# A change to a kernel

A Trainium2 kernel in raw Bass. Each change is traced through the code before it is run; then its result is given, and at the end why.

## The inputs

From the reference program:

~~~python
kernel_name = 'mk_gnn_resnorm_d4_gnn_r64_ef5f40'
~~~

The reference program's inputs, by name, type and shape:

~~~text
x: float32 [50000, 256]
src: int32 [12500]
dst: int32 [12500]
edge_attr_8: float32 [12500, 8]
edge_weight: float32 [12500]
L0_gnn_eps: float32 [1]
L0_gnn_W1: float32 [256, 256]
L0_gnn_b1: float32 [256]
L0_gnn_g1: float32 [256]
L0_gnn_be1: float32 [256]
L0_gnn_W2: float32 [256, 256]
L0_gnn_b2: float32 [256]
L0_gnn_g2: float32 [256]
L0_gnn_be2: float32 [256]
L1_gnn_W: float32 [4, 256, 64]
L1_gnn_a: float32 [4, 1, 128]
L2_gnn_Wq: float32 [256, 256]
L2_gnn_Wk: float32 [256, 256]
L2_gnn_Wv: float32 [256, 256]
L2_gnn_Wo: float32 [256, 256]
L3_gnn_W: float32 [256, 256]
L3_gnn_att_src: float32 [4, 64]
L3_gnn_att_dst: float32 [4, 64]
L3_gnn_bias: float32 [256]
~~~

## The kernel

This version passes the check below. Parts that the changes do not touch are left out, as marked.

~~~python
from contextlib import ExitStack
import concourse.bass as bass
import concourse.mybir as mybir
import numpy as np
F32 = mybir.dt.float32
I32 = mybir.dt.int32
BF16 = mybir.dt.bfloat16
ALU = mybir.AluOpType
ACT = mybir.ActivationFunctionType
X = mybir.AxisListType.X
N, F, E = 50000, 256, 12500
P = 125
T = E // P
CH = 4 * P
NCH = N // CH
KH = F // 128
EPS = 1e-5
ALPHA = 0.2
H1, C1 = 4, 64
H2, C2 = 8, 32
BIG = 3.0e38
TINY = 1.0e-37
# ... lines 23 to 26 left out
    def __init__(self, eng, u):
        self.eng, self.u, self.known = eng, u, {}
    def value(self, scale, offset=0):
# ... lines 30 to 40 left out
class Chain:
    def __init__(self, eng, sem, base=0):
        self.eng, self.sem, self.base, self.n = eng, sem, base, 0
    def step(self, ins):
        self.go(ins)
        self.done()
    def go(self, ins):
        ins.then_inc(self.sem, 1)
        self.n += 1
    def done(self):
        self.eng.wait_ge(self.sem, self.base + self.n)
def stages(eng, steps, tiles=100, total=None):
    total = tiles if total is None else total
# ... lines 54 to 56 left out
        for k, step in enumerate(steps):
# ... lines 58 to 62 left out
        uses = {}
# ... lines 64 to 71 left out
def each_tile(eng, body, tiles=100, total=None):
    stages(eng, [body], tiles, total)
def two_stages(eng, first, second, tiles=100, total=None):
# ... lines 75 to 77 left out
class Phase:
    def __init__(self, nc, name):
        self.nc, self.name = nc, name
        self.ctx = ExitStack()
        self.sems = []
    def sb(self, name, shape, dt=F32):
        return self.ctx.enter_context(self.nc.sbuf_tensor(f"{self.name}_{name}", shape, dt))
    def ps(self, name, shape, dt=F32):
        return self.ctx.enter_context(self.nc.psum_tensor(f"{self.name}_{name}", shape, dt))
    def sem(self, name):
        s = self.nc.alloc_semaphore(f"{self.name}_{name}")
        self.sems.append(s)
        return s
# ... lines 91 to 100 left out
    def __init__(self, ph, pool, rows):
        self.pool, self.bound, self.started = pool, pool.to_reg(rows - 1), ph.sem("started")
# ... lines 103 to 112 left out
    ph = Phase(nc, "setup")
    s_dma, s_g, s_g2, s_v = ph.sem("dma"), ph.sem("masks"), ph.sem("iota"), ph.sem("steps")
    s_w = ph.sem("wrow")
# ... lines 116 to 186 left out
            ch.step(dve.tensor_scalar(env["bias_all"][:, :], env["bias_all"][:, :], 1.0, None, ALU.add))
            ch.step(dve.memset(env["one3"][:, :], 1.0))
            ch.step(dve.tensor_copy(rest[:, :], env["bias_all"][0:3, :]))
# ... lines 190 to 202 left out
    ph = Phase(nc, "hist")
    hot = ph.sb("hot", [P, 2, 2, 2, 256], BF16)
    count = ph.sb("count", [128, 2, 2, 256])
    incl = ph.sb("incl", [128, 2, 2, 256])
    tot = ph.sb("tot", [128, 4])
# ... lines 208 to 210 left out
    acc = ph.ps("acc", [128, 2, 512])
    off = ph.ps("off", [128, 512])
    s_hot, s_used = ph.pair("hot"), ph.pair("used")
    s_v, s_all, s_tot, s_off, s_one = ph.sem("steps"), ph.sem("counted"), ph.sem("totals"), ph.sem("offsets"), ph.sem("ones")
# ... lines 215 to 275 left out
    ph = Phase(nc, "rank")
# ... lines 277 to 289 left out
    rows = ph.ps("rows", [128, 4, 128])
# ... lines 291 to 295 left out
        ph.sem(n) for n in ("hot", "keyb", "table", "hotT", "counted", "transposed", "looked", "same_before", "found",
                            "place", "xc", "gram", "seed", "ones"))
# ... lines 298 to 437 left out
    ph = Phase(nc, "seg")
    nxt = ph.sb("next", [P, 2, 2])
    lead = ph.sb("lead", [P, T + 1])
# ... lines 441 to 444 left out
    rows = ph.ps("rows", [128, 2, 128])
    s_dma, s_v, s_m, s_t, s_n = ph.sem("loads"), ph.sem("steps"), ph.sem("minus"), ph.sem("rows"), ph.sem("first")
# ... lines 447 to 462 left out
                ch.step(dve.tensor_tensor(meta["same"][:, 1:T], k[:, 1:T], k[:, 0:T - 1], ALU.is_equal))
                ch.step(dve.tensor_scalar(lead[:, 0:T], k, k[:, 0:1], None, ALU.is_equal))
                ch.step(dve.memset(lead[:, T:T + 1], 0.0))
                ch.step(dve.tensor_tensor(meta["lead_end"][:, :], lead[:, 0:T], lead[:, 1:T + 1], ALU.subtract))
# ... lines 467 to 485 left out
                ch.step(dve.scalar_tensor_tensor(out=env["meta"][key]["carry"][:, :], in0=rows[0:P, key, 0:P], scalar=k[:, T - 1:T],
                                                 in1=env["after"][0:P, 0:P], op0=ALU.is_equal, op1=ALU.mult))
# ... lines 488 to 494 left out
def gin_edges(nc, env, d):
    ph = Phase(nc, "gin")
    meta, rec, gram, carry = env["meta"][0], env["srec"][0], env["gram"], env["meta"][0]["carry"]
    gix = ph.sb("gix", [P, 2, 2], I32)
    wix = ph.sb("wix", [P, 2], I32)
    xd, xs = ph.sb("xd", [P, 2, F]), ph.sb("xs", [P, 2, F])
    msg, hs = ph.sb("msg", [P, 2, F]), ph.sb("hs", [P, 2, F])
    acc, lead = ph.sb("acc", [P, 2, F]), ph.sb("lead", [P, F])
    am, both, hrow = ph.sb("am", [P, 2, F]), ph.sb("both", [P, 2, F + 4]), ph.sb("hrow", [P, 2, F])
    cps = ph.ps("carried", [P, 512])
    s_ix, s_wx, s_d, s_s = ph.pair("index"), ph.pair("write_index"), ph.pair("dst_rows"), ph.pair("src_rows")
    s_msg, s_hs, s_v, s_out = ph.pair("message"), ph.pair("scaled"), ph.pair("steps"), ph.pair("rows_ready")
    s_gr, s_sc = ph.pair("gram"), ph.pair("scattered")
    s_init, s_c = ph.sem("init"), ph.sem("carried")
    K = 5
    with nc.Block() as block:
# ... lines 511 to 550 left out
        def _(dve):
# ... lines 552 to 567 left out
                ch.step(dve.scalar_tensor_tensor(out=acc[:, s, :], in0=acc[:, 1 - s, :], scalar=meta["same"][:, col(t)],
                                                 in1=msg[:, s, :], op0=ALU.mult, op1=ALU.add))
                ch.step(dve.scalar_tensor_tensor(out=lead[:, :], in0=acc[:, s, :], scalar=meta["lead_end"][:, col(t)],
                                                 in1=lead[:, :], op0=ALU.mult, op1=ALU.add))
                rows_of(ch, acc[:, s, :], t, s, use)
            each_tile(dve, tile)
            last = Use(dve, T // 2)
# ... lines 575 to 590 left out
def rsqrt(act, ch, out, tmp, in_):
    ch.step(act.activation(tmp, in_, ACT.Ln))
    ch.step(act.activation(out, tmp, ACT.Exp, scale=-0.5))
def moments(nc, env):
    ph = Phase(nc, "mom")
# ... lines 596 to 599 left out
    s_v, s_z, s_q, s_a, s_w = ph.sem("steps"), ph.sem("z"), ph.sem("sums"), ph.sem("rsqrt"), ph.sem("var")
# ... lines 601 to 648 left out
class At:
    def __init__(self, turn, unroll, a):
        self.turn, self.unroll, self.a = turn, unroll, a
    def count(self, per=1, plus=0):
        if isinstance(self.turn, int):
            return per * (self.turn * self.unroll + self.a) + plus
        return self.turn * (per * self.unroll) + (per * self.a + plus)
    def slot(self, ring):
        return self.a % ring
    def uses(self, ring, per=1, plus=0):
        if isinstance(self.turn, int):
            return per * ((self.turn * self.unroll + self.a) // ring) + plus
        return self.turn * (per * self.unroll // ring) + (per * (self.a // ring) + plus)
# ... lines 662 to 665 left out
    def is_lead(self):
        return isinstance(self.turn, int) and self.turn * self.unroll + self.a == T
def wait(eng, sem, value):
    if not (isinstance(value, int) and value <= 0):
        eng.wait_ge(sem, value)
RING = 4
def run_stages(eng, steps, total, tiles=100, unroll=RING, behind=4):
    most = max(lag for lag, _ in steps)
    head = unroll * -(-(most + behind) // unroll)
    for t in range(head):
        for lag, step in steps:
            if 0 <= t - lag < total:
                step(At(0, unroll, t - lag))
    with eng.Fori(head // unroll, tiles // unroll) as turn:
# ... lines 680 to 686 stand in the diff
def bn_rows(dve, ch, hold, stats, mv, rows):
    groups = rows.shape[1]
    for j in range(groups):
        ch.go(dve.bn_stats(stats[:, j, :], rows[:, j, :]))
    ch.done()
    dve.sem_inc(hold, 1)
# ... lines 693 to 695 left out
def mlp(nc, env):
    ph = Phase(nc, "mlp")
# ... lines 698 to 701 left out
    stats = ph.sb("stats", [128, KH, NCH, 6])
    mv = ph.sb("mv", [128, KH, 2])
    cols = ph.sb("cols", [128, 12, KH])
    tp, y1, y2 = ph.ps("tp", [128, 2, KH, 512]), ph.ps("y1", [128, KH, 512]), ph.ps("y2", [128, KH, 512])
    s_h, s_o = ph.pair("h"), ph.pair("y2_stored")
    s_t, s_hT, s_1, s_r, s_2, s_y, s_st = (ph.sem(n) for n in ("transposed", "hT", "y1", "r", "y2", "y2_copied", "stats"))
    s_v, s_a, s_w = ph.sem("steps"), ph.sem("rsqrt"), ph.sem("var")
    w1, w2, aff = env["w1"], env["w2"], env["affine"]
    h_v = env["H"].rearrange("(c p j) f -> c p j f", p=P, j=4)
    with nc.Block() as block:
        @block.sync
        def _(sp):
            def load(at):
# ... lines 715 to 727 left out
        def _(pe):
            def turn(at):
# ... lines 730 to 756 left out
        def _(act):
# ... lines 758 to 764 left out
            def relu(at):
                s = at.slot(2)
                wait(act, s_2, at.count(KH, -KH))
                for m in range(KH):
                    act.wait_ge(s_1, at.count(KH, m + 1))
                    act.activation(r[:, s, m, :], y1[:, m, 0:CH], ACT.Relu, bias=aff[:, 1, m:m + 1],
                                   scale=aff[:, 0, m:m + 1]).then_inc(s_r, 1)
# ... lines 772 to 799 left out
def nodes(nc, env, d):
    ph = Phase(nc, "nodes")
    J, HC, LONG = 2, CH // 2, 2 * RING
# ... lines 803 to 805 left out
    x3 = ph.sb("x3", [P, LONG, J, F])
    x3T, ex = ph.sb("x3T", [128, RING, KH, HC]), ph.sb("exp", [P, RING, J, F])
    el, v, out = ph.sb("elu", [P, RING, J, F]), ph.sb("v", [P, RING, J, F]), ph.sb("out", [P, RING, J, F])
    st, mv = ph.sb("stats", [P, RING, J, 6]), ph.sb("mv", [P, RING, J, 2])
    q, lnq, r, nm = (ph.sb(n, [P, RING, 3, J]) for n in ("q", "lnq", "r", "nm"))
# ... lines 811 to 814 left out
    (s_z, s_zp, s_u, s_q, s_r, s_nm, s_x1, s_x2, s_x3, s_t3, s_c3, s_xp, s_ex, s_el, s_v, s_q2, s_r2, s_out) = (
        ph.sem(n) for n in ("z", "zp", "u", "q", "r", "nm", "x1", "x2", "x3", "x3T", "x3T_copied", "xp", "exp", "elu", "v", "q2", "r2", "out"))
    c_a, c_b, c_ra, c_rb, s_hold, s_hold_p = (ph.sem(n) for n in ("steps_a", "steps_b", "rsqrt_a", "rsqrt_b", "hold", "hold_pool"))
    aff, w_self = env["affine"], env["w_self"]
    x_v, x1_v, x2_v, out_v = (a.rearrange("(c p j) f -> c p j f", p=P, j=4) for a in (d["x"], env["X1"], env["X2"], d["out"]))
    tiles = 2 * NCH
# ... lines 821 to 944 left out
            def elus(at):
                s, b = at.slot(RING), at.slot(2)
                dve.wait_ge(s_ex, at.count(1, 1))
                wait(dve, s_v, at.count(1, 1 - RING))
                dve.scalar_tensor_tensor(out=el[:, s, :, :].rearrange("p j f -> p (j f)"), in0=ex[:, s, :, :].rearrange("p j f -> p (j f)"),
                                         scalar=1.0, in1=xp[:, b, :, :].rearrange("p j f -> p (j f)"), op0=ALU.min, op1=ALU.max).then_inc(s_el, 1)
# ... lines 951 to 977 left out
            def add(at):
                s = at.slot(RING)
                pool.wait_ge(s_el, at.count(1, 1))
                pool.wait_ge(s_x3, at.count(J, J))
                wait(pool, s_out, at.count(J, J - J * RING))
                pool.tensor_tensor(v[:, s, :, :], el[:, s, :, :], x3[:, at.slot(LONG), :, :], ALU.add).then_inc(s_v, 1)
            run_stages(pool, [(10, add), (5, first_two)], tiles, tiles, LONG, LONG)
    ph.end()
def gat_edges(nc, env, d):
    ph = Phase(nc, "gat")
    meta, carry = env["meta"][0], env["meta"][0]["carry"]
    w, ws, w_self = env["w_gat"], env["w_gat_s"], env["w_self"]
    HW = F + 2 * H1
    gix, wix = ph.sb("gix", [P, RING, 2], I32), ph.sb("wix", [P, RING], I32)
    xd, xs = ph.sb("xd", [P, RING, F]), ph.sb("xs", [P, RING, F])
    xT = ph.sb("xT", [128, RING, 4, P])
    low, hg, msg = ph.sb("low", [P, RING, HW]), ph.sb("hg", [P, RING, HW]), ph.sb("msg", [P, RING, F + H1])
    sc = ph.sb("scores", [P, RING, 4, H1])
    acc, lead = ph.sb("acc", [P, RING, F + H1]), ph.sb("lead", [P, F + H1])
    den, rr = ph.sb("den", [P, RING, H1]), ph.sb("rr", [P, RING, H1])
    hn, g, e1, e2 = (ph.sb(n, [P, RING, F]) for n in ("hn", "g", "e1", "e2"))
    elu, u, x2, x3 = (ph.sb(n, [P, RING, F]) for n in ("elu", "u", "x2", "x3"))
    st, mv, q, lnq, r, nm = (ph.sb(n, [P, RING, k]) for n, k in (("st", 6), ("mv", 2), ("q", 2), ("lnq", 2), ("r", 2), ("nm", 2)))
    x3T = ph.sb("x3T", [128, RING, KH, P])
    t1, ex, el, v, out = (ph.sb(n, [P, RING, F]) for n in ("t1", "ex", "el", "v", "out"))
    neg = ph.sb("neg", [P, RING, 1])
    st3, mv3, q3, lnq3, r3, nm3 = (ph.sb(n, [P, RING, k]) for n, k in (("st3", 6), ("mv3", 2), ("q3", 1), ("lnq3", 1), ("r3", 1), ("nm3", 1)))
    tp, hp = ph.ps("tp", [128, 2, 4, 128]), ph.ps("hp", [P, 2, 512])
    tp3, xp, cps = ph.ps("tp3", [128, 4, 128]), ph.ps("xp", [P, 2, 512]), ph.ps("cps", [P, 512])
# ... lines 1007 to 1011 left out
     s_ex, s_t1, s_v, s_q3, s_out) = (ph.sem(n) for n in names)
    c1, c2, c3, c4, c5, ca, cb = (ph.sem(f"steps{k}") for k in range(7))
    s_init, s_c, s_hold = ph.sem("init"), ph.sem("carried"), ph.sem("hold")
    with nc.Block() as block:
# ... lines 1016 to 1107 left out
            def elus(at):
                s = at.slot(RING)
                act.wait_ge(s_g, at.count(1, 1))
                wait(act, s_u, at.count(1, 1 - RING))
                act.activation(e1[:, s, :], g[:, s, :], ACT.Exp).then_inc(s_e1, 1)
                act.wait_ge(s_e1, at.count(1, 1))
                act.activation(e2[:, s, :], e1[:, s, :], ACT.Exp, bias=env["minus1"][0:P, :]).then_inc(s_e2, 1)
# ... lines 1115 to 1142 left out
        def _(dve):
# ... lines 1144 to 1185 left out
            def residual(at):
                s = at.slot(RING)
                ch = Chain(dve, c4, at.count(6))
                dve.wait_ge(s_e2, at.count(1, 1))
                dve.wait_ge(s_s[s], at.uses(RING, 16, 16))
                ch.step(dve.scalar_tensor_tensor(out=elu[:, s, :], in0=hn[:, s, :], scalar=0.0, in1=e2[:, s, :],
                                                 op0=ALU.max, op1=ALU.add))
                wait(dve, s_x2, at.count(1, 1 - RING))
                wait(dve, s_x3, at.count(1, 1 - RING))
                ch.step(dve.scalar_tensor_tensor(out=u[:, s, :], in0=elu[:, s, :], scalar=-1.0, in1=xs[:, s, :],
                                                 op0=ALU.add, op1=ALU.add))
                dve.sem_inc(s_u, 1)
                ch.step(dve.bn_stats(st[:, s, :], u[:, s, :]))
                dve.sem_inc(s_hold, 1)
                ch.step(dve.bn_aggr(mv[:, s, :], st[:, s, :]))
                wait(dve, s_r, at.count(1, 1 - RING))
                ch.step(dve.tensor_scalar(q[:, s, 0:1], mv[:, s, 1:2], EPS, None, ALU.add))
                ch.step(dve.tensor_scalar(q[:, s, 1:2], mv[:, s, 1:2], 1.0 + EPS, EPS * EPS, ALU.mult, ALU.add))
                dve.sem_inc(s_q, 1)
            def norms(at):
                s = at.slot(RING)
                dve.wait_ge(s_r, at.count(1, 1))
                wait(dve, s_w2[s], at.uses(RING, 16))
                dve.tensor_scalar(x2[:, s, :], u[:, s, :], mv[:, s, 0:1], r[:, s, 0:1], ALU.subtract, ALU.mult).then_inc(s_x2, 1)
                wait(dve, s_w3[s], at.uses(RING, 16))
                wait(dve, s_v, at.count(1, 1 - RING))
                wait(dve, s_t3, at.count(1, 1 - RING))
                dve.tensor_scalar(x3[:, s, :], u[:, s, :], mv[:, s, 0:1], r[:, s, 1:2], ALU.subtract, ALU.mult).then_inc(s_x3, 1)
            def biased(at):
                s, b = at.slot(RING), at.slot(2)
                dve.wait_ge(s_xp, at.count(1, 1))
                wait(dve, s_ex, at.count(1, 1 - RING))
                dve.tensor_tensor(t1[:, s, :], xp[:, b, 0:F], env["bias_all"][0:P, :], ALU.add).then_inc(s_t1, 1)
            def last(at):
                s = at.slot(RING)
                ch = Chain(dve, c5, at.count(6))
                dve.wait_ge(s_ex, at.count(1, 1))
                dve.wait_ge(s_t1, at.count(1, 1))
                ch.step(dve.scalar_tensor_tensor(out=el[:, s, :], in0=ex[:, s, :], scalar=1.0, in1=t1[:, s, :], op0=ALU.min, op1=ALU.max))
                wait(dve, s_out, at.count(1, 1 - RING))
                ch.step(dve.tensor_tensor(v[:, s, :], el[:, s, :], x3[:, s, :], ALU.add))
                dve.sem_inc(s_v, 1)
                ch.step(dve.bn_stats(st3[:, s, :], v[:, s, :]))
                dve.sem_inc(s_hold, 1)
                ch.step(dve.bn_aggr(mv3[:, s, :], st3[:, s, :]))
                wait(dve, s_out, at.count(1, 1 - RING))
                ch.step(dve.tensor_scalar(neg[:, s, :], mv3[:, s, 0:1], -1.0, None, ALU.mult))
                ch.step(dve.tensor_scalar(q3[:, s, :], mv3[:, s, 1:2], EPS, None, ALU.add))
                dve.sem_inc(s_q3, 1)
            run_stages(dve, [(8, last), (7, biased), (5, norms), (4, residual), (2, sums), (1, score)], T + 1)
    ph.end()
def segment_max(nc, env, name, value, most, heads):
# ... lines 1238 to 1246 left out
    rows = ph.ps("rows", [P, 2 * heads + 4, 128])
    s_v, s_ends, s_rows = ph.sem("steps"), ph.sem("ends"), ph.sem("rows")
    with nc.Block() as block:
        @block.vector
        def _(dve):
# ... lines 1252 to 1266 left out
            dve.sem_inc(s_ends, 1)
            dve.wait_ge(s_rows, 1)
# ... lines 1269 to 1276 left out
                ch.step(dve.tensor_tensor(most[:, t, :], most[:, t, :], full[:, mine, :], ALU.max))
            spread(most)
        @block.tensor
        def _(pe):
            pe.wait_ge(s_ends, 1)
            for n in range(2 * heads + 2):
# ... lines 1283 to 1293 stand in the diff
    gix = ph.sb("gix", [P, RING, 2], I32)
    xd, xs = ph.sb("xd", [P, RING, F]), ph.sb("xs", [P, RING, F])
    xT = ph.sb("xT", [128, RING, 4, P])
    qs, prod, dot = ph.sb("qs", [P, RING, F]), ph.sb("prod", [P, RING, F]), ph.sb("dot", [P, RING, H2])
    tp, kq, vp = ph.ps("tp", [128, 2, 4, 128]), ph.ps("kq", [P, 2, 512]), ph.ps("vp", [P, 2, 512])
    s_d, s_s, s_o = ([ph.sem(f"{n}{k}") for k in range(RING)] for n in ("dst_rows", "src_rows", "kept"))
    s_ix, s_t, s_xT, s_p, s_qs, s_V, s_dot, c1 = (ph.sem(n) for n in ("index", "transposed", "xT", "projected", "q", "v", "scored", "steps"))
    w_kv, w_q = env["w_kv"], env["w_q"]
    with nc.Block() as block:
        @block.gpsimd
        def _(pool):
            dram = Rows(ph, pool, N)
            def fetch(at):
                s = at.slot(RING)
                wait(pool, s_t, at.count(1, 1 - RING))
                wait(pool, s_o[s], at.uses(RING, 32))
# ... lines 1310 to 1347 left out
        def _(act):
# ... lines 1349 to 1353 left out
            def copy_out(at):
# ... lines 1355 to 1357 left out
                act.mul(qs[:, s, :], kq[:, b, F:2 * F], float(C2) ** 0.5).then_inc(s_qs, 1)
                act.copy(V[:, at.col, :].rearrange("p o f -> p (o f)"), vp[:, b, 0:F]).then_inc(s_V, 1)
            run_stages(act, [(1, copy_out), (0, copy_rows)], T)
        @block.vector
        def _(dve):
            def dots(at):
# ... lines 1364 to 1367 left out
                ch.step(dve.tensor_reduce(dot[:, s, :], prod[:, s, :].rearrange("p (h c) -> p h c", h=H2), X, ALU.add))
                ch.step(dve.tensor_tensor(score[:, at.col, :].rearrange("p o h -> p (o h)"), dot[:, s, :],
                                          rec[:, at.col, 4:4 + H2].rearrange("p o h -> p (o h)"), ALU.add))
                dve.sem_inc(s_dot, 1)
            run_stages(dve, [(1, dots)], T)
    ph.end()
# ... lines 1374 to 1400 stand in the diff
            def put(at):
                s = at.slot(RING)
                wait(pool, s_w[s], at.uses(RING, 16))
                pool.tensor_copy(wix[:, s:s + 1], meta["write"][:, at.col]).then_inc(s_wx, 1)
                pool.wait_ge(s_wx, at.count(1, 1))
                pool.wait_ge(s_x3, at.count(1, 1))
                dram.scatter(env["X3"], wix[:, s:s + 1], x3[:, s, :], s_w[s])
            run_stages(pool, [(0, put)], T + 1)
            for s in range(RING):
                pool.wait_ge(s_w[s], 16 * (T // RING + (s == 0)))
        @block.tensor
        def _(pe):
# ... lines 1413 to 1420 stand in the diff
                    mm = pe.transpose(tp[:, b, k, 0:P], on[:, s, 128 * k:128 * k + 128], env["ident"][0:P, 0:P])
                mm.then_inc(s_t, 1)
            def product(at):
                s, b = at.slot(RING), at.slot(2)
                pe.wait_ge(s_onT, at.count(1, 1))
                wait(pe, s_u, at.count(1, -1))
                for k in range(KH):
                    mm = pe.matmul(op[:, b, 0:F], onT[:, s, k, :], w_o[:, k, :], start=(k == 0), stop=(k == 1))
                mm.then_inc(s_o, 1)
            run_stages(pe, [(1, product), (0, turn)], T + 1)
        @block.scalar
        def _(act):
            act.wait_ge(s_a, 1)
            act.activation(score[:, :, :], score[:, :, :], ACT.Exp).then_inc(s_a, 1)
            def copy(at):
                s, b = at.slot(RING), at.slot(2)
                act.wait_ge(s_t, at.count(1, 1))
# ... lines 1438 to 1450 stand in the diff
            dve.memset(lead[:, :], 0.0).then_inc(s_init, 1)
            ch = Chain(dve, c0)
            ch.step(dve.tensor_tensor(score[:, :, :], score[:, :, :], most[:, :, :], ALU.subtract))
# ... lines 1454 to 1502 stand in the diff
        score = ctx.enter_context(nc.sbuf_tensor("att_score", [P, T, H2], F32))
        most = ctx.enter_context(nc.sbuf_tensor("att_most", [P, T, H2], F32))
        attention_scores(nc, env, V, score)
        segment_max(nc, env, "attm", score, most, H2)
        attention_sums(nc, env, V, score, most)
def self_scores(nc, env, V, edge, loop):
# ... lines 1509 to 1511 left out
    xd, xs = ph.sb("xd", [P, RING, F]), ph.sb("xs", [P, RING, F])
# ... lines 1513 to 1515 left out
    s_d, s_s, s_o, s_o2 = ([ph.sem(f"{n}{k}") for k in range(RING)] for n in ("dst_rows", "src_rows", "kept", "kept_h"))
    s_ix, s_t, s_xT, s_p, s_V, s_hd, s_sc, c1 = (ph.sem(n) for n in ("index", "transposed", "xT", "projected", "v", "hd", "scored", "steps"))
    with nc.Block() as block:
# ... lines 1519 to 1569 left out
        def _(act):
# ... lines 1571 to 1575 left out
            def copy_out(at):
# ... lines 1577 to 1582 left out
                act.copy(hd[:, s, :], dp[:, b, 0:F + 8]).then_inc(s_hd, 1)
            run_stages(act, [(1, copy_out), (0, copy_rows)], T)
        @block.vector
        def _(dve):
            def scores(at):
# ... lines 1588 to 1593 left out
                for n, out in enumerate((edge, loop)):
                    ch.step(dve.scalar_tensor_tensor(out=out[:, at.col, :].rearrange("p o h -> p (o h)"), in0=sc[:, s, n, :], scalar=ALPHA,
                                                     in1=sc[:, s, n, :], op0=ALU.mult, op1=ALU.max))
                dve.sem_inc(s_sc, 1)
            run_stages(dve, [(1, scores)], T)
    ph.end()
# ... lines 1600 to 1630 stand in the diff
                pool.tensor_copy(wix[:, s:s + 1], meta["write"][:, at.col]).then_inc(s_wx, 1)
# ... lines 1632 to 1644 stand in the diff
            act.activation(edge[:, :, :], edge[:, :, :], ACT.Exp).then_inc(s_a, 1)
            act.activation(loop[:, :, :], loop[:, :, :], ACT.Exp).then_inc(s_a, 1)
            def exps(at):
                s = at.slot(RING)
                act.wait_ge(s_t1, at.count(1, 1))
# ... lines 1650 to 1662 stand in the diff
            dve.memset(lead[:, :], 0.0).then_inc(s_init, 1)
            ch = Chain(dve, c0)
            ch.step(dve.tensor_tensor(finite[:, :, :], most[:, :, :], most[:, :, :], ALU.subtract))
# ... lines 1666 to 1725 stand in the diff
        V = ctx.enter_context(nc.sbuf_tensor("self_v", [P, T, F], F32))
        edge, loop, top, most = (ctx.enter_context(nc.sbuf_tensor(f"self_{n}", [P, T, H1], F32)) for n in ("edge", "loop", "top", "most"))
        self_scores(nc, env, V, edge, loop)
        larger(nc, edge, loop, top)
        segment_max(nc, env, "selfm", top, most, H1)
        self_sums(nc, env, d, V, edge, loop, most)
def larger(nc, edge, loop, top):
    ph = Phase(nc, "larger")
    done = ph.sem("done")
    with nc.Block() as block:
        @block.vector
        def _(dve):
            dve.tensor_tensor(top[:, :, :], edge[:, :, :], loop[:, :, :], ALU.max).then_inc(done, 1)
            dve.wait_ge(done, 1)
    ph.end()
def graph_net(nc, d, upto="all", debug=None):
    with ExitStack() as ctx:
        def sb(name, shape, dt=F32):
            return ctx.enter_context(nc.sbuf_tensor(name, shape, dt))
# ... lines 1745 to 1770 left out
        last = len(order) if upto == "all" else order.index(upto) + 1
        with ExitStack() as early:
            env["gram"] = early.enter_context(nc.psum_tensor("gram", [128, KH, 512], F32))
            with ExitStack() as sort:
                env["rec"] = sort.enter_context(nc.sbuf_tensor("rec", [P, T, RC], F32))
                env["digit"] = sort.enter_context(nc.sbuf_tensor("digit", [P, 2, 2, T], F32))
                env["base"] = sort.enter_context(nc.sbuf_tensor("base", [128, 2, 2, 256], F32))
# ... lines 1778 to 1821 left out
~~~

## The check

Each version is built for the chip and then run in the instruction-level simulator with its race detector on. The run must end, and the outputs must be finite and agree with the reference within bounds. A version can fail by a data race, a semaphore race, a deadlock, NaN or inf, wrong values, a read of memory that it has not written, or a refusal by the build. The simulator fills memory that was never written with NaN and refuses most reads of bytes that still belong to an earlier tile.

## Change 1, to the kernel above

~~~diff
--- before.py
+++ after.py
@@ -680,7 +680,7 @@
         for a in range(unroll):
             for lag, step in steps:
                 step(At(turn, unroll, a - lag))
-    for t in range(tiles, total + most):
+    for t in range(unroll * (tiles // unroll), total + most):
         for lag, step in steps:
             if 0 <= t - lag < total:
                 step(At(0, unroll, t - lag))
@@ -1283,11 +1283,44 @@
                 mm = pe.transpose(rows[:, n, 0:P], ends[:, n, 0:P], env["ident"][0:P, 0:P])
             mm.then_inc(s_rows, 1)
     ph.end()
-def running_sums(dve, ch, meta, acc, lead, msg, at, s):
-    ch.step(dve.scalar_tensor_tensor(out=acc[:, s, :], in0=acc[:, (s - 1) % RING, :], scalar=meta["same"][:, at.col],
-                                     in1=msg[:, s, :], op0=ALU.mult, op1=ALU.add))
-    ch.step(dve.scalar_tensor_tensor(out=lead[:, :], in0=acc[:, s, :], scalar=meta["lead_end"][:, at.col],
-                                     in1=lead[:, :], op0=ALU.mult, op1=ALU.add))
+class Sums:
+    def __init__(self, ph, dve, meta, V, weights, acc, msg, lead, carried, heads):
+        self.dve, self.meta, self.V, self.weights, self.heads = dve, meta, V, weights, heads
+        self.acc, self.msg, self.lead, self.carried = acc, msg, lead, carried
+        self.summed, self.sem_msg, self.sem_lead, self.sem_carry = (ph.sem(n) for n in ("summed", "messages", "lead_summed", "carried"))
+    def messages(self, at):
+        if at.is_lead:
+            return
+        dve, s, H = self.dve, at.slot(RING), self.heads
+        a = self.weights[:, at.col, :].rearrange("p o h -> p (o h)")
+        wait(dve, self.summed, at.count(1, 1 - RING))
+        dve.tensor_copy(self.msg[:, s, F:F + H], a).then_inc(self.sem_msg, 1)
+        dve.tensor_tensor(self.msg[:, s, 0:F].rearrange("p (h c) -> p h c", h=H),
+                          self.V[:, at.col, :].rearrange("p o (h c) -> p (o h) c", h=H),
+                          a.unsqueeze(2).broadcast_to([P, H, F // H]), ALU.mult).then_inc(self.sem_msg, 1)
+    def add(self, at):
+        dve, s = self.dve, at.slot(RING)
+        if at.is_lead:
+            dve.wait_ge(self.sem_lead, T)
+            dve.wait_ge(self.sem_carry, 1)
+            dve.tensor_tensor(self.acc[:, s, :], self.carried, self.lead[:, :], ALU.add).then_inc(self.summed, 1)
+            return
+        dve.wait_ge(self.sem_msg, at.count(2, 2))
+        wait(dve, self.summed, at.count(1))
+        wait(dve, self.sem_lead, at.count(1, 1 - RING))
+        dve.scalar_tensor_tensor(out=self.acc[:, s, :], in0=self.acc[:, (s - 1) % RING, :], scalar=self.meta["same"][:, at.col],
+                                 in1=self.msg[:, s, :], op0=ALU.mult, op1=ALU.add).then_inc(self.summed, 1)
+    def keep_lead(self, at):
+        if at.is_lead:
+            return
+        dve, s = self.dve, at.slot(RING)
+        dve.wait_ge(self.summed, at.count(1, 1))
+        wait(dve, self.sem_lead, at.count(1))
+        dve.scalar_tensor_tensor(out=self.lead[:, :], in0=self.acc[:, s, :], scalar=self.meta["lead_end"][:, at.col],
+                                 in1=self.lead[:, :], op0=ALU.mult, op1=ALU.add).then_inc(self.sem_lead, 1)
+    def carry_over(self, pe, carry):
+        pe.wait_ge(self.summed, T)
+        pe.matmul(self.carried, carry[:, :], self.acc[:, (T - 1) % RING, :], start=True, stop=True).then_inc(self.sem_carry, 1)
 def attention_scores(nc, env, V, score):
     ph = Phase(nc, "att1")
     meta, rec = env["meta"][1], env["srec"][1]
@@ -1374,27 +1407,28 @@
 def attention_sums(nc, env, V, score, most):
     ph = Phase(nc, "att2")
     meta, carry, w_o = env["meta"][1], env["meta"][1]["carry"], env["w_o"]
-    W = F + H2
+    W, LONG = F + H2, 2 * RING
     wix = ph.sb("wix", [P, RING], I32)
-    xd, msg, acc, lead = ph.sb("xd", [P, RING, F]), ph.sb("msg", [P, RING, W]), ph.sb("acc", [P, RING, W]), ph.sb("lead", [P, W])
-    den = ph.sb("den", [P, RING, H2])
-    rr, on, onT = ph.sb("rr", [P, RING, H2]), ph.sb("on", [P, RING, F]), ph.sb("onT", [128, RING, KH, P])
+    xd, msg, acc, lead = ph.sb("xd", [P, LONG, F]), ph.sb("msg", [P, RING, W]), ph.sb("acc", [P, RING, W]), ph.sb("lead", [P, W])
+    den, rr = ph.sb("den", [P, RING, H2]), ph.sb("rr", [P, RING, H2])
+    on, onT = ph.sb("on", [P, RING, F]), ph.sb("onT", [128, RING, KH, P])
     u, x3 = ph.sb("u", [P, RING, F]), ph.sb("x3", [P, RING, F])
-    st, mv, q, lnq, r = (ph.sb(n, [P, RING, k]) for n, k in (("st", 6), ("mv", 2), ("q", 1), ("lnq", 1), ("r", 1)))
+    st, mv, neg, q, lnq, r, nm = (ph.sb(n, [P, RING, k]) for n, k in (("st", 6), ("mv", 2), ("neg", 1), ("q", 1), ("lnq", 1), ("r", 1), ("nm", 1)))
     tp, op, cps = ph.ps("tp", [128, 2, 4, 128]), ph.ps("op", [P, 2, 512]), ph.ps("cps", [P, 512])
-    s_l, s_w = ([ph.sem(f"{n}{k}") for k in range(RING)] for n in ("kept_rows", "stored"))
-    (s_wx, s_a, s_msg, s_on, s_t, s_onT, s_o, s_u, s_q, s_r, s_x3, s_init, s_c, s_hold, c0, c1, c2, c3, ca) = (
-        ph.sem(n) for n in ("windex", "weights", "msgs", "normed", "transposed", "copied", "product", "u", "q", "r", "x3",
-                            "init", "carried", "hold", "steps0", "steps1", "steps2", "steps3", "rsqrt"))
+    s_l, s_w = [ph.sem(f"kept_rows{k}") for k in range(LONG)], [ph.sem(f"stored{k}") for k in range(RING)]
+    (s_wx, s_a, s_den, s_rr, s_on, s_t, s_onT, s_o, s_u, s_st, s_mv, s_q, s_x3, s_init, s_hold, c0, ca) = (
+        ph.sem(n) for n in ("windex", "weights", "den", "rr", "normed", "transposed", "copied", "product", "u", "stats", "mv", "q", "x3",
+                            "init", "hold", "steps0", "rsqrt"))
+    sums = Sums(ph, nc.vector, meta, V, score, acc, msg, lead, cps[:, 0:W], H2)
     with nc.Block() as block:
         @block.sync
         def _(sp):
             def load(at):
-                s = at.slot(RING)
-                wait(sp, s_u, at.count(1, 1 - RING))
+                s = at.slot(LONG)
+                wait(sp, s_u, at.count(1, 1 - LONG))
                 src = env["D2"][slice(0, 1) if at.is_lead else at.col, :, :].rearrange("o p f -> (o p) f")
                 load_rows(sp, xd[:, s, :], src, s_l[s])
-            run_stages(sp, [(0, load)], T + 1)
+            run_stages(sp, [(0, load)], T + 1, unroll=LONG, behind=LONG)
         @block.gpsimd
         def _(pool):
             dram = Rows(ph, pool, N)
@@ -1413,8 +1447,7 @@
             def turn(at):
                 s, b = at.slot(RING), at.slot(2)
                 if at.is_lead:
-                    pe.wait_ge(s_msg, T)
-                    pe.matmul(cps[:, 0:W], carry[:, :], acc[:, (T - 1) % RING, :], start=True, stop=True).then_inc(s_c, 1)
+                    sums.carry_over(pe, carry)
                 pe.wait_ge(s_on, at.count(1, 1))
                 wait(pe, s_onT, at.count(1, -1))
                 for k in range(KH):
@@ -1438,13 +1471,8 @@
                 wait(act, s_o, at.count(1, 1 - RING))
                 act.copy(onT[:, s, :, :], tp[:, b, 0:KH, 0:P]).then_inc(s_onT, 1)
             def norm(at):
-                s = at.slot(RING)
-                act.wait_ge(s_q, at.count(1, 1))
-                wait(act, s_x3, at.count(1, 1 - RING))
-                ch = Chain(act, ca, at.count(2))
-                rsqrt(act, ch, r[:, s, :], lnq[:, s, :], q[:, s, :])
-                act.sem_inc(s_r, 1)
-            run_stages(act, [(2, norm), (0, copy)], T + 1)
+                normalise(act, ca, at, s_q, q, lnq, r, neg, nm, u, x3, s_w, s_x3)
+            run_stages(act, [(4, norm), (0, copy)], T + 1)
         @block.vector
         def _(dve):
             dve.memset(acc[:, RING - 1, :], 0.0).then_inc(s_init, 1)
@@ -1454,49 +1482,64 @@
             dve.sem_inc(s_a, 1)
             dve.wait_ge(s_a, 2)
             dve.wait_ge(s_init, 2)
-            def sums(at):
-                s = at.slot(RING)
-                ch = Chain(dve, c1, at.count(4))
-                if at.is_lead:
-                    dve.wait_ge(s_c, 1)
-                    ch.step(dve.tensor_tensor(acc[:, s, :], cps[:, 0:W], lead[:, :], ALU.add))
-                else:
-                    a = score[:, at.col, :].rearrange("p o h -> p (o h)")
-                    ch.step(dve.tensor_copy(msg[:, s, F:W], a))
-                    ch.step(dve.tensor_tensor(msg[:, s, 0:F].rearrange("p (h c) -> p h c", h=H2),
-                                              V[:, at.col, :].rearrange("p o (h c) -> p (o h) c", h=H2),
-                                              a.unsqueeze(2).broadcast_to([P, H2, C2]), ALU.mult))
-                    running_sums(dve, ch, meta, acc, lead, msg, at, s)
-                dve.sem_inc(s_msg, 1)
-                ch = Chain(dve, c2, at.count(3))
-                ch.step(dve.tensor_scalar(den[:, s, :], acc[:, s, F:W], TINY, None, ALU.max))
-                ch.step(dve.reciprocal(rr[:, s, :], den[:, s, :]))
+            def add(at):
+                wait(dve, s_on, at.count(1, 1 - RING))
+                wait(dve, s_den, at.count(1, 1 - RING))
+                sums.add(at)
+            def denominators(at):
+                s = at.slot(RING)
+                dve.wait_ge(sums.summed, at.count(1, 1))
+                wait(dve, s_rr, at.count(1, 1 - RING))
+                dve.tensor_scalar(den[:, s, :], acc[:, s, F:W], TINY, None, ALU.max).then_inc(s_den, 1)
+            def reciprocals(at):
+                s = at.slot(RING)
+                dve.wait_ge(s_den, at.count(1, 1))
+                wait(dve, s_on, at.count(1, 1 - RING))
+                dve.reciprocal(rr[:, s, :], den[:, s, :]).then_inc(s_rr, 1)
+            def quotients(at):
+                s = at.slot(RING)
+                dve.wait_ge(s_rr, at.count(1, 1))
                 wait(dve, s_t, at.count(1, 1 - RING))
-                ch.step(dve.tensor_tensor(on[:, s, :].rearrange("p (h c) -> p h c", h=H2),
-                                          acc[:, s, 0:F].rearrange("p (h c) -> p h c", h=H2),
-                                          rr[:, s, :].unsqueeze(2).broadcast_to([P, H2, C2]), ALU.mult))
-                dve.sem_inc(s_on, 1)
+                dve.tensor_tensor(on[:, s, :].rearrange("p (h c) -> p h c", h=H2),
+                                  acc[:, s, 0:F].rearrange("p (h c) -> p h c", h=H2),
+                                  rr[:, s, :].unsqueeze(2).broadcast_to([P, H2, C2]), ALU.mult).then_inc(s_on, 1)
             def residual(at):
                 s, b = at.slot(RING), at.slot(2)
-                ch = Chain(dve, c3, at.count(4))
                 dve.wait_ge(s_o, at.count(1, 1))
-                dve.wait_ge(s_l[s], at.uses(RING, 32, 32))
+                dve.wait_ge(s_l[at.slot(LONG)], at.uses(LONG, 32, 32))
                 wait(dve, s_x3, at.count(1, 1 - RING))
-                ch.step(dve.tensor_tensor(u[:, s, :], op[:, b, 0:F], xd[:, s, :], ALU.add))
-                dve.sem_inc(s_u, 1)
-                ch.step(dve.bn_stats(st[:, s, :], u[:, s, :]))
-                dve.sem_inc(s_hold, 1)
-                ch.step(dve.bn_aggr(mv[:, s, :], st[:, s, :]))
-                wait(dve, s_r, at.count(1, 1 - RING))
-                ch.step(dve.tensor_scalar(q[:, s, :], mv[:, s, 1:2], EPS, None, ALU.add))
-                dve.sem_inc(s_q, 1)
-            def norms(at):
-                s = at.slot(RING)
-                dve.wait_ge(s_r, at.count(1, 1))
-                wait(dve, s_w[s], at.uses(RING, 16))
-                dve.tensor_scalar(x3[:, s, :], u[:, s, :], mv[:, s, 0:1], r[:, s, :], ALU.subtract, ALU.mult).then_inc(s_x3, 1)
-            run_stages(dve, [(3, norms), (2, residual), (0, sums)], T + 1)
+                dve.tensor_tensor(u[:, s, :], op[:, b, 0:F], xd[:, at.slot(LONG), :], ALU.add).then_inc(s_u, 1)
+            stats, aggregate, last = row_moments(dve, u, s_u, st, s_st, mv, s_mv, q, neg, s_q, s_x3, s_hold)
+            run_stages(dve, [(0, sums.messages), (3, residual), (0, add), (4, stats), (0, sums.keep_lead), (0, denominators),
+                             (4, aggregate), (1, quotients), (0, reciprocals), (4, last)], T + 1, unroll=LONG, behind=LONG)
     ph.end()
+def row_moments(dve, rows, s_rows, st, s_st, mv, s_mv, q, neg, s_q, s_used, s_hold):
+    def stats(at):
+        s = at.slot(RING)
+        dve.wait_ge(s_rows, at.count(1, 1))
+        wait(dve, s_mv, at.count(1, 1 - RING))
+        dve.bn_stats(st[:, s, :], rows[:, s, :]).then_inc(s_st, 1)
+    def aggregate(at):
+        s = at.slot(RING)
+        wait(dve, s_q, at.count(2, 2 - 2 * RING))
+        dve.wait_ge(s_st, at.count(1, 1))
+        dve.sem_inc(s_hold, 1)
+        dve.bn_aggr(mv[:, s, :], st[:, s, :]).then_inc(s_mv, 1)
+    def last(at):
+        s = at.slot(RING)
+        dve.wait_ge(s_mv, at.count(1, 1))
+        wait(dve, s_used, at.count(1, 1 - RING))
+        dve.tensor_scalar(q[:, s, :], mv[:, s, 1:2], EPS, None, ALU.add).then_inc(s_q, 1)
+        dve.tensor_scalar(neg[:, s, :], mv[:, s, 0:1], -1.0, None, ALU.mult).then_inc(s_q, 1)
+    return stats, aggregate, last
+def normalise(act, sem, at, s_q, q, lnq, r, neg, nm, rows, out, s_stored, s_out):
+    s = at.slot(RING)
+    act.wait_ge(s_q, at.count(2, 2))
+    ch = Chain(act, sem, at.count(3))
+    rsqrt(act, ch, r[:, s, :], lnq[:, s, :], q[:, s, :])
+    ch.step(act.activation(nm[:, s, :], neg[:, s, :], ACT.Copy, scale=r[:, s, :]))
+    wait(act, s_stored[s], at.uses(RING, 16))
+    act.activation(out[:, s, :], rows[:, s, :], ACT.Identity, bias=nm[:, s, :], scale=r[:, s, :]).then_inc(s_out, 1)
 def attention(nc, env, d):
     with ExitStack() as ctx:
         V = ctx.enter_context(nc.sbuf_tensor("att_v", [P, T, F], F32))
@@ -1600,31 +1643,48 @@
 def self_sums(nc, env, d, V, edge, loop, most):
     ph = Phase(nc, "self2")
     meta, carry = env["meta"][1], env["meta"][1]["carry"]
-    W = F + H1
+    W, LONG = F + H1, 2 * RING
     finite = ph.sb("finite", [P, T, H1])
     wix = ph.sb("wix", [P, RING], I32)
-    xd, msg, acc, lead = ph.sb("xd", [P, RING, 2 * F]), ph.sb("msg", [P, RING, W]), ph.sb("acc", [P, RING, W]), ph.sb("lead", [P, W])
-    own, tot = ph.sb("own", [P, RING, F]), ph.sb("tot", [P, RING, F])
+    xd, msg, acc, lead = ph.sb("xd", [P, LONG, 2 * F]), ph.sb("msg", [P, RING, W]), ph.sb("acc", [P, RING, W]), ph.sb("lead", [P, W])
     den, rr = ph.sb("den", [P, RING, H1]), ph.sb("rr", [P, RING, H1])
-    agg, t1, ex, el, v, out = (ph.sb(n, [P, RING, F]) for n in ("agg", "t1", "ex", "el", "v", "out"))
-    st, mv, q, lnq, r = (ph.sb(n, [P, RING, k]) for n, k in (("st", 6), ("mv", 2), ("q", 1), ("lnq", 1), ("r", 1)))
+    t1, ex, v, out = (ph.sb(n, [P, RING, F]) for n in ("t1", "ex", "v", "out"))
+    st, mv, neg, q, lnq, r, nm = (ph.sb(n, [P, RING, k]) for n, k in (("st", 6), ("mv", 2), ("neg", 1), ("q", 1), ("lnq", 1), ("r", 1), ("nm", 1)))
     cps = ph.ps("cps", [P, 512])
-    s_l, s_w = ([ph.sem(f"{n}{k}") for k in range(RING)] for n in ("kept_rows", "stored"))
-    (s_wx, s_a, s_msg, s_t1, s_ex, s_v, s_q, s_r, s_out, s_init, s_c, s_hold, c0, c1, c2, c3, ca) = (
-        ph.sem(n) for n in ("windex", "weights", "msgs", "t1", "exp", "v", "q", "r", "out",
-                            "init", "carried", "hold", "steps0", "steps1", "steps2", "steps3", "rsqrt"))
+    s_l, s_w = [ph.sem(f"kept_rows{k}") for k in range(LONG)], [ph.sem(f"stored{k}") for k in range(RING)]
+    (s_wx, s_a, s_own, s_den, s_rr, s_tot, s_quot, s_t1, s_ex, s_el, s_v, s_st, s_mv, s_q, s_out, s_init, s_hold, c0, ca) = (
+        ph.sem(n) for n in ("windex", "weights", "own", "den", "rr", "totals", "quotients", "t1", "exp", "elu", "v", "stats", "mv", "q", "out",
+                            "init", "hold", "steps0", "rsqrt"))
+    sums = Sums(ph, nc.vector, meta, V, edge, acc, msg, lead, cps[:, 0:W], H1)
+    def heads(ap):
+        return ap.rearrange("p (h c) -> p h c", h=H1)
+    def each_head(ap):
+        return ap.unsqueeze(2).broadcast_to([P, H1, C1])
+    def mine(at):
+        return loop[:, 0, :] if at.is_lead else loop[:, at.col, :].rearrange("p o h -> p (o h)")
     with nc.Block() as block:
         @block.sync
         def _(sp):
             def load(at):
-                s = at.slot(RING)
-                wait(sp, s_v, at.count(1, 1 - RING))
+                s = at.slot(LONG)
+                wait(sp, s_v, at.count(1, 1 - LONG))
                 src = env["D3"][slice(0, 1) if at.is_lead else at.col, :, :].rearrange("o p f -> (o p) f")
                 load_rows(sp, xd[:, s, :], src, s_l[s])
-            run_stages(sp, [(0, load)], T + 1)
+            run_stages(sp, [(0, load)], T + 1, unroll=LONG, behind=LONG)
         @block.gpsimd
         def _(pool):
             dram = Rows(ph, pool, N)
+            pool.wait_ge(s_a, 3)
+            def own(at):
+                s, l = at.slot(RING), at.slot(LONG)
+                pool.wait_ge(s_l[l], at.uses(LONG, 32, 32))
+                wait(pool, s_el, at.count(1, 1 - RING))
+                pool.tensor_tensor(heads(t1[:, s, :]), heads(xd[:, l, F:2 * F]), each_head(mine(at)), ALU.mult).then_inc(s_own, 1)
+            def add(at):
+                s, l = at.slot(RING), at.slot(LONG)
+                pool.wait_ge(s_el, at.count(1, 1))
+                wait(pool, s_out, at.count(1, 1 - RING))
+                pool.tensor_tensor(v[:, s, :], ex[:, s, :], xd[:, l, 0:F], ALU.add).then_inc(s_v, 1)
             def put(at):
                 s = at.slot(RING)
                 wait(pool, s_w[s], at.uses(RING, 16))
@@ -1632,13 +1692,12 @@
                 pool.wait_ge(s_wx, at.count(1, 1))
                 pool.wait_ge(s_out, at.count(1, 1))
                 dram.scatter(d["out"], wix[:, s:s + 1], out[:, s, :], s_w[s])
-            run_stages(pool, [(0, put)], T + 1)
+            run_stages(pool, [(0, own), (6, put), (3, add)], T + 1, unroll=LONG, behind=LONG)
             for s in range(RING):
                 pool.wait_ge(s_w[s], 16 * (T // RING + (s == 0)))
         @block.tensor
         def _(pe):
-            pe.wait_ge(s_msg, T)
-            pe.matmul(cps[:, 0:W], carry[:, :], acc[:, (T - 1) % RING, :], start=True, stop=True).then_inc(s_c, 1)
+            sums.carry_over(pe, carry)
         @block.scalar
         def _(act):
             act.wait_ge(s_a, 1)
@@ -1650,13 +1709,8 @@
                 wait(act, s_v, at.count(1, 1 - RING))
                 act.activation(ex[:, s, :], t1[:, s, :], ACT.Exp, bias=env["minus1"][0:P, :]).then_inc(s_ex, 1)
             def norm(at):
-                s = at.slot(RING)
-                act.wait_ge(s_q, at.count(1, 1))
-                wait(act, s_out, at.count(1, 1 - RING))
-                ch = Chain(act, ca, at.count(2))
-                rsqrt(act, ch, r[:, s, :], lnq[:, s, :], q[:, s, :])
-                act.sem_inc(s_r, 1)
-            run_stages(act, [(1, norm), (0, exps)], T + 1)
+                normalise(act, ca, at, s_q, q, lnq, r, neg, nm, v, out, s_w, s_out)
+            run_stages(act, [(3, norm), (0, exps)], T + 1)
         @block.vector
         def _(dve):
             dve.memset(acc[:, RING - 1, :], 0.0).then_inc(s_init, 1)
@@ -1666,60 +1720,47 @@
             ch.step(dve.tensor_scalar(finite[:, :, :], finite[:, :, :], 0.0, None, ALU.is_equal))
             ch.step(dve.tensor_scalar(most[:, :, :], most[:, :, :], -BIG, BIG, ALU.max, ALU.min))
             ch.step(dve.tensor_tensor(most[:, :, :], most[:, :, :], finite[:, :, :], ALU.mult))
-            ch.step(dve.tensor_tensor(edge[:, :, :], edge[:, :, :], most[:, :, :], ALU.subtract))
+            ch.go(dve.tensor_tensor(edge[:, :, :], edge[:, :, :], most[:, :, :], ALU.subtract))
             ch.step(dve.tensor_tensor(loop[:, :, :], loop[:, :, :], most[:, :, :], ALU.subtract))
             dve.sem_inc(s_a, 1)
             dve.wait_ge(s_a, 3)
             dve.wait_ge(s_init, 2)
-            def heads(ap):
-                return ap.rearrange("p (h c) -> p h c", h=H1)
-            def each_head(ap):
-                return ap.unsqueeze(2).broadcast_to([P, H1, C1])
-            def sums(at):
-                s = at.slot(RING)
-                ch = Chain(dve, c1, at.count(4))
-                if at.is_lead:
-                    dve.wait_ge(s_c, 1)
-                    ch.step(dve.tensor_tensor(acc[:, s, :], cps[:, 0:W], lead[:, :], ALU.add))
-                else:
-                    a = edge[:, at.col, :].rearrange("p o h -> p (o h)")
-                    ch.step(dve.tensor_copy(msg[:, s, F:W], a))
-                    ch.step(dve.tensor_tensor(heads(msg[:, s, 0:F]), V[:, at.col, :].rearrange("p o (h c) -> p (o h) c", h=H1),
-                                              each_head(a), ALU.mult))
-                    running_sums(dve, ch, meta, acc, lead, msg, at, s)
-                dve.sem_inc(s_msg, 1)
-                mine = loop[:, 0, :] if at.is_lead else loop[:, at.col, :].rearrange("p o h -> p (o h)")
-                ch = Chain(dve, c2, at.count(7))
-                dve.wait_ge(s_l[s], at.uses(RING, 32, 32))
-                ch.step(dve.tensor_tensor(heads(own[:, s, :]), heads(xd[:, s, F:2 * F]), each_head(mine), ALU.mult))
-                ch.step(dve.tensor_tensor(tot[:, s, :], own[:, s, :], acc[:, s, 0:F], ALU.add))
-                ch.step(dve.tensor_tensor(den[:, s, :], acc[:, s, F:W], mine, ALU.add))
-                ch.step(dve.tensor_scalar(den[:, s, :], den[:, s, :], TINY, None, ALU.max))
-                ch.step(dve.reciprocal(rr[:, s, :], den[:, s, :]))
-                ch.step(dve.tensor_tensor(heads(agg[:, s, :]), heads(tot[:, s, :]), each_head(rr[:, s, :]), ALU.mult))
-                wait(dve, s_ex, at.count(1, 1 - RING))
-                ch.step(dve.tensor_tensor(t1[:, s, :], agg[:, s, :], env["bias_all"][0:P, :], ALU.add))
-                dve.sem_inc(s_t1, 1)
-            def residual(at):
-                s = at.slot(RING)
-                ch = Chain(dve, c3, at.count(5))
+            def add(at):
+                wait(dve, s_tot, at.count(1, 1 - RING))
+                wait(dve, s_den, at.count(1, 1 - RING))
+                sums.add(at)
+            def denominators(at):
+                s = at.slot(RING)
+                dve.wait_ge(sums.summed, at.count(1, 1))
+                wait(dve, s_rr, at.count(1, 1 - RING))
+                dve.scalar_tensor_tensor(out=den[:, s, :], in0=acc[:, s, F:W], scalar=TINY, in1=mine(at),
+                                         op0=ALU.max, op1=ALU.add).then_inc(s_den, 1)
+            def reciprocals(at):
+                s = at.slot(RING)
+                dve.wait_ge(s_den, at.count(1, 1))
+                wait(dve, s_quot, at.count(1, 1 - RING))
+                dve.reciprocal(rr[:, s, :], den[:, s, :]).then_inc(s_rr, 1)
+            def totals(at):
+                s = at.slot(RING)
+                dve.wait_ge(s_own, at.count(1, 1))
+                dve.tensor_tensor(t1[:, s, :], t1[:, s, :], acc[:, s, 0:F], ALU.add).then_inc(s_tot, 1)
+            def quotients(at):
+                s = at.slot(RING)
+                dve.wait_ge(s_tot, at.count(1, 1))
+                dve.wait_ge(s_rr, at.count(1, 1))
+                dve.tensor_tensor(heads(t1[:, s, :]), heads(t1[:, s, :]), each_head(rr[:, s, :]), ALU.mult).then_inc(s_quot, 1)
+            def biased(at):
+                s = at.slot(RING)
+                dve.wait_ge(s_quot, at.count(1, 1))
+                dve.tensor_tensor(t1[:, s, :], t1[:, s, :], env["bias_all"][0:P, :], ALU.add).then_inc(s_t1, 1)
+            def elus(at):
+                s = at.slot(RING)
                 dve.wait_ge(s_ex, at.count(1, 1))
-                ch.step(dve.scalar_tensor_tensor(out=el[:, s, :], in0=ex[:, s, :], scalar=1.0, in1=t1[:, s, :], op0=ALU.min, op1=ALU.max))
-                wait(dve, s_out, at.count(1, 1 - RING))
-                ch.step(dve.tensor_tensor(v[:, s, :], el[:, s, :], xd[:, s, 0:F], ALU.add))
-                dve.sem_inc(s_v, 1)
-                ch.step(dve.bn_stats(st[:, s, :], v[:, s, :]))
-                dve.sem_inc(s_hold, 1)
-                ch.step(dve.bn_aggr(mv[:, s, :], st[:, s, :]))
-                wait(dve, s_r, at.count(1, 1 - RING))
-                ch.step(dve.tensor_scalar(q[:, s, :], mv[:, s, 1:2], EPS, None, ALU.add))
-                dve.sem_inc(s_q, 1)
-            def norms(at):
-                s = at.slot(RING)
-                dve.wait_ge(s_r, at.count(1, 1))
-                wait(dve, s_w[s], at.uses(RING, 16))
-                dve.tensor_scalar(out[:, s, :], v[:, s, :], mv[:, s, 0:1], r[:, s, :], ALU.subtract, ALU.mult).then_inc(s_out, 1)
-            run_stages(dve, [(2, norms), (1, residual), (0, sums)], T + 1)
+                dve.scalar_tensor_tensor(out=ex[:, s, :], in0=ex[:, s, :], scalar=1.0, in1=t1[:, s, :], op0=ALU.min, op1=ALU.max).then_inc(s_el, 1)
+            stats, aggregate, last = row_moments(dve, v, s_v, st, s_st, mv, s_mv, q, neg, s_q, s_out, s_hold)
+            run_stages(dve, [(0, sums.messages), (3, elus), (0, add), (4, stats), (0, sums.keep_lead), (0, denominators),
+                             (4, aggregate), (1, totals), (0, reciprocals), (4, last), (1, quotients), (2, biased)],
+                       T + 1)
     ph.end()
 def self_loops(nc, env, d):
     with ExitStack() as ctx:
~~~

### Trace

**Step 1. Hunks in the diff's order.**
- `run_stages`: the tail starts at `unroll * (tiles // unroll)` instead of `tiles`.
- `running_sums` becomes class `Sums`: semaphores `summed`, `messages`, `lead_summed`, `carried`; buffers `acc`, `msg`, `lead`; PSUM `cps`.
- `attention_sums`: `xd` and `s_l` go to 8 slots; new `neg`, `nm`; new semaphores `s_den`, `s_rr`, `s_st`, `s_mv`. The load uses `unroll=LONG`. On PE the lead branch of `turn` calls `carry_over`. ACT `norm` calls `normalise` at lag 4. The DVE body is split into ten stages, with `quotients` at lag 1.
- New helpers `row_moments` and `normalise`.
- `self_sums`: `xd` gets 8 slots; `own`, `tot`, `agg`, `el` go away. Pool takes `own` and `add`; PE runs only `carry_over`; ACT `norm` moves to lag 3; DVE gets twelve stages.

**Step 2. Trip counts of `run_stages`.** For DVE in `attention_sums`, most = 4, behind = 8, unroll = 8, so head = 16. `Fori(2, 12)` covers t = 16 to 95, and the tail is `range(96, 105)`. No trip is lost or doubled. With unroll 4 the tail starts at 100, as before. The smallest index inside the loop is 16 - 4 = 12, so `at.count(1, 1 - RING)` stays positive. `uses(LONG, 32, 32)` gives turn * 32 plus 32 * (a // 8) + 32, and floor division keeps a negative `a` right: a = -3 gives slot 5 and one use less. This place closes on `return self.turn * (per * self.unroll // ring) + ...`.

**Step 3. First trips of DVE in `attention_sums`.** Trip 0: `messages(0)` brings `sem_msg` to 2. `add(0)` waits for 2, reads `acc[:, 3]` (cleared, guarded by `s_init` 2) and brings `summed` to 1. `keep_lead(0)` waits `summed` 1 and brings `sem_lead` to 1. `denominators(0)` and `reciprocals(0)` follow, each with a wait on its producer. `quotients(0)` is not issued until trip 1, being lag 1. So `s_on` reaches 1 in trip 1, and in general `s_on` reaches i+1 in trip i+1.

**Step 4. Slot reuse in that chain.** Does `add(4)` overwrite `acc` slot 0 under a reader? The readers are `keep_lead(0)` (`sem_lead` >= 1), `denominators(0)` (`s_den` >= 1), `quotients(0)` (`s_on` >= 1) and `add(1)` (`summed` >= 4). All four are waited for. `msg` slot 0 is rewritten by `messages(4)` after `summed` >= 1, the increment of its reader. `rr` is guarded by `s_on`, `on` by `s_t`, `u` by `s_x3`, `st` by `s_mv`, `mv` by `s_q` at `2 - 2 * RING`. No unguarded pair among these.

**Step 5. A middle trip, t = 50.** `residual(47)` waits `s_o` >= 48. `product(47)` needs the copy of 47, which needs `turn(47)`, which needs `s_on` >= 48, given by `quotients(47)` in trip 48. That is two trips earlier, so it is met. ACT `norm(46)` waits `s_q` >= 94, from `last(46)` in trip 50; ACT has already made copy(47), which `residual(47)` needs. The steady state moves.

**Step 6. The last trips, where the lead tile comes.** PE runs `[(1, product), (0, turn)]`. Its trip 99 is `product(98)`, then `turn(99)`, which executes `pe.wait_ge(s_on, at.count(1, 1))`, that is `s_on` >= 100. Its trip 100 is `product(99)`, then `turn(100)`, where `if at.is_lead: sums.carry_over(pe, carry)` issues the matmul that increments `sem_carry`. So `sem_carry` can rise only once PE has passed the wait for `s_on` >= 100.

DVE trip 100 is `messages(100)` (returns at once), `residual(97)`, `add(100)`, `stats(96)`, `keep_lead(100)`, `denominators(100)`, `aggregate(96)`, `quotients(99)`, and so on. `add(100)` takes the lead branch of `Sums.add`: `self.dve.wait_ge(self.sem_lead, T)` in effect, satisfied by `keep_lead(99)` in trip 99, then `dve.wait_ge(self.sem_carry, 1)`.

The increment that takes `s_on` to 100 belongs to `quotients(99)`. Its lag is 1, so it is issued in trip 100, behind `add(100)` in the list. Up to there `s_on` is 99, from `quotients(98)` in trip 99.

**Step 7. Could anything else break that circle?** The only increment of `s_on` in the printed lines is in `quotients`, and of `sem_carry` in `carry_over`. Each engine has its own in-order instruction stream, and a wait blocks everything behind it on that engine, as the Trainium skill's architecture page describes (own sequencer and program counter, joined only by semaphores). PE's ability to pull weight loads ahead does not move a matmul past a wait in `turn(99)`. Hence DVE sits at `sem_carry` >= 1 and PE at `s_on` >= 100. Before the change `sums(99)` raised `s_on` to 100 within its own trip, so PE passed.

**Step 8. `self_sums`, for the same question.** There PE has nothing in front of `carry_over`, whose wait is `summed` >= 100, given by `add(99)` in trip 99. `add(100)` also waits `s_tot` >= 97 and `s_den` >= 97, from earlier trips. This phase does not close such a circle. Pool's `own(i)` rewrites `t1` after `s_el` >= i - 3, which its last reader increments; `add` rewrites `v` after `s_out`.

**Step 9. Operands and space.** Pool's new operands (`t1`, `xd`, `loop`, `ex`, `v`) are all SBUF, so the ban on PSUM for GpSimd is kept. Only one DVE input in `residual` (`op`) and in the lead `add` (`carried`) is in PSUM. In `self_sums` `xd` grows by 8 KiB and four 4 KiB buffers leave; `attention_sums` gains about 4 KiB and remains smaller than the old `self_sums`. `neg` and `nm` are written before they are read (`last`, then `normalise`).

**Step 10. Weighing.** No race or refusal shows in the printed lines ahead of the lead tile. The circle in step 6 depends on no timing: it comes on every schedule when `attention_sums` reaches tile 100. The forecast is a hang, DVE waiting for the carried matmul and PE for the quotients of tile 99.

Verdict before the run: it deadlocks (chance of passing: 3 in 100).

### Result

The version deadlocked.

~~~text
DeadlockException: Deadlock detected!
simulate(): machine quiescent with 6 timeline(s) still parked — deadlock:
  Core 0: PE waits for DVE, DVE waits for PE.
  The program has branches, so an instruction said to be still to come may never run.
  Core 0: PE is stuck at I-11031 (EventSemaphore, just before kernel.py:1454): att2_normed (Sem116) is 99 and must be >= 100. DVE I-12413 (TensorTensor, kernel.py:1503) would add 1, but comes 8 instructions after I-12400, where DVE is stuck; 1 more instruction would add to it.
  Core 0: DVE is stuck at I-12400 (TensorTensor, kernel.py:1306): att2_carried (Sem132) is 0 and must be >= 1. PE I-11041 (Matmult, kernel.py:1323) would add 1, but comes 8 instructions after I-11031, where PE is stuck.
  Core 0: ACT is stuck at I-11209 (EventSemaphore, just before kernel.py:1472): att2_transposed (Sem117) is 99 and must be >= 100. PE I-11003 (Matmult, kernel.py:1454) adds 1 on each pass of its loop, and PE is stuck in that loop at I-11031; 4 more instructions would add to it.
  Core 0: SP is stuck at I-12492 (EventSemaphore, just after kernel.py:99): barrier_Pool_Activation_PE_DVE_SP_release (Sem97) is 0 and must be >= 1. PL I-12495 (EventSemaphore, just before kernel.py:94) would add 4, but comes 27 instructions after I-10875, where PL is stuck; 9 more instructions would add to it.
  Core 0: PL is stuck at I-10875 (EventSemaphore, just before kernel.py:110): att2_x3 (Sem124) is 96 and must be >= 97. ACT I-11135 (Activation, kernel.py:1542) adds 1 on each pass of its loop, and ACT is stuck in that loop at I-11209; 8 more instructions would add to it.
~~~

## Trying a fix

Step 6 already found this circle: PE at `att2_normed` 99 of 100 in `turn(99)`, DVE at `att2_carried` 0 of 1 in `add(100)`. ACT, Pool and SP only wait behind them. The repair can issue `quotients(99)` before `add(100)`; PE's tile 99 lies inside its `Fori`, so the DVE list is the simpler place.

~~~diff
--- before.py
+++ after.py
@@ -1511,6 +1511,6 @@
                 dve.tensor_tensor(u[:, s, :], op[:, b, 0:F], xd[:, at.slot(LONG), :], ALU.add).then_inc(s_u, 1)
             stats, aggregate, last = row_moments(dve, u, s_u, st, s_st, mv, s_mv, q, neg, s_q, s_x3, s_hold)
-            run_stages(dve, [(0, sums.messages), (3, residual), (0, add), (4, stats), (0, sums.keep_lead), (0, denominators),
-                             (4, aggregate), (1, quotients), (0, reciprocals), (4, last)], T + 1, unroll=LONG, behind=LONG)
+            run_stages(dve, [(0, sums.messages), (3, residual), (1, quotients), (0, add), (4, stats), (0, sums.keep_lead), (0, denominators),
+                             (4, aggregate), (0, reciprocals), (4, last)], T + 1, unroll=LONG, behind=LONG)
     ph.end()
 def row_moments(dve, rows, s_rows, st, s_st, mv, s_mv, q, neg, s_q, s_used, s_hold):
~~~

In trip 100 `residual(97)` and `quotients(99)` now precede `add(100)`, so `s_on` reaches 100, PE passes `turn(99)` and `product(99)`, and `carry_over` runs. `quotients(99)` needs only `reciprocals(99)` of trip 99 and an old transpose. All waits and counts stay. The main risk is a race or hang in `self_sums`, which this run never reached; its printed waits look complete, though its engine interleaving is new. Chance of passing: 85 in 100.

The patched version passed the check.

The run confirms that the circle is gone and that `self_sums`, which the failing run never reached, also passes in the simulator; the patched version was not run on a chip. The patch cures the fault by order alone: no wait or count changes. It gives up one freedom: `add(t)` now stands behind `quotients(t-1)` and its waits on `s_rr` and `s_t`.

## Why change 1 failed

The rule is that each engine runs its own instruction stream and meets the others only by semaphores (the Trainium skill's architecture page), so an increment issued behind a wait on the same engine cannot help to satisfy it, either directly or through another engine that needs it first. Before the change `sums(99)` did `dve.sem_inc(s_on, 1)` within its own trip. The skill's hang page lists unsatisfiable waits as a cause, so a chip would hang too (not run).

The trace in hindsight. Step 6 decided it: it gave the trip, the two waits and the place of `quotients(99)` behind `add(100)`. The trip counts of step 2 hold on recounting (head 16, `Fori(2, 12)`, tail 96 to 104). The result bears out step 7, that nothing unseen raises either semaphore in time. Step 8's claim that `self_sums` closes no such circle was not tested by the failing run, which stopped earlier; the patched version, which leaves `self_sums` alone, bears it out.

To carry over. When a fused stage is split into stages with different lags, trace each cross-engine wait, those in the last tile's special branch included: check that no increment which the other engine needs before it signals is issued behind the wait for that signal.
